# A change to a kernel

A Trainium2 kernel in Tile for eight cores. Each change is traced through the code before it is run; then its result is given, and at the end why.

## The inputs

From the reference program:

~~~python
kernel_name = 'mk_audio_tower_d1_tok_audfeat256_r4_b3420e'
~~~

The reference program's inputs, by name, type and shape, before any split over the cores:

~~~text
x: bfloat16 [64, 256, 128]
L0_tok_filt: bfloat16 [8, 128]
L0_tok_W_k: bfloat16 [1024, 64]
L0_tok_b_k: bfloat16 [64]
L0_attn_x_mix: bfloat16 [6, 64]
L0_attn_W_r: bfloat16 [64, 64]
L0_attn_W_k: bfloat16 [64, 64]
L0_attn_W_v: bfloat16 [64, 64]
L0_attn_W_o: bfloat16 [64, 64]
L0_attn_A_w: bfloat16 [64, 64]
L0_attn_B_w: bfloat16 [64, 64]
L0_attn_b_w: bfloat16 [64]
L0_attn_A_a: bfloat16 [64, 64]
L0_attn_B_a: bfloat16 [64, 64]
L0_attn_b_a: bfloat16 [64]
L0_attn_A_g: bfloat16 [64, 128]
L0_attn_B_g: bfloat16 [128, 64]
L0_attn_k_k: bfloat16 [64]
L0_attn_k_a: bfloat16 [64]
L0_attn_r_k: bfloat16 [64]
L0_attn_gn_w: bfloat16 [64]
L0_attn_gn_b: bfloat16 [64]
L0_ffn_gamma: bfloat16 [64]
L0_ffn_beta: bfloat16 [64]
L0_ffn_Wr: bfloat16 [64, 8]
L0_ffn_br: bfloat16 [8]
L0_ffn_W1: bfloat16 [8, 64, 128]
L0_ffn_b1: bfloat16 [8, 128]
L0_ffn_W2: bfloat16 [8, 128, 64]
L0_ffn_b2: bfloat16 [8, 64]
~~~

## The kernel

This version passes the check below. Parts that the changes do not touch are left out, as marked.

~~~python
import numpy as np
import ml_dtypes
import concourse.bass as bass
from concourse import mybir
F32 = mybir.dt.float32
F16 = mybir.dt.float16
BF16 = mybir.dt.bfloat16
I32 = mybir.dt.int32
U16 = mybir.dt.uint16
ACT = mybir.ActivationFunctionType
OP = mybir.AluOpType
DECAY_SCALE = -0.6065306597126334
KSH = 56.0 * float(np.log(2.0))
NLEV = 7
def _bc(ap, dim, n):
    shape = list(ap.shape)
    shape[dim] = n
    return ap.broadcast_to(shape)
def input_shard_spec():
    return {"x": (("core_a", "core_b", "hbm"), None, None)}
def _consts():
    i = np.arange(128)
    ident = np.eye(128)
    half = (i[:, None] // 64) == (i[None, :] // 64)
    cblk = np.eye(128) - half / 64.0
    tri = (i[:, None] <= i[None, :]) * 1.0
    avg2 = np.zeros((128, 2))
# ... lines 28 to 32 left out
    cdup = np.tile(c64, (2, 2))
    idup = np.tile(np.eye(64), (2, 2))
# ... lines 35 to 47 left out
def kernel(tc, ins, outs):
# ... lines 49 to 54 left out
    A = lambda n: ins["L0_attn_" + n]
    Fn = lambda n: ins["L0_ffn_" + n]
    x = ins["x"]
    SHARE = {"he0": ("big", 2), "he1": ("big", 2)}
    for a, b in (("og", "t1"), ("sqo", "sqk"), ("sqh", "sqk"), ("h2s", "asb"), ("yg", "tw"), ("repa", "rep"),
                 ("repo", "rep"), ("reph", "rep"), ("gt6", "gt"), ("gt7", "gt"), ("svb", "gt"), ("sq", "sqk"), ("repk", "sgt")):
        SHARE[a] = (b, 1)
    for j in range(8):
        SHARE[f"zs{j // 4}{j % 4}"] = ("zs", 3)
    for j, a in enumerate(("Vt", "ksb", "kf", "gsb")):
        SHARE[f"zq{j}"] = (a, 1)
    with tc.sbuf_pool(name="const", bufs=1) as cp, tc.sbuf_pool(name="work", bufs=1) as work, tc.psum_pool(
        name="ps0", bufs=3
    ) as pp0, tc.psum_pool(name="ps1", bufs=3) as pp1, tc.psum_pool(name="ps2", bufs=2) as pp2:
        pools = [pp0, pp1, pp2]
        def psq(q, shape, dt=F32):
            return pools[q].tile(shape, dt, name=f"ps{q}", tag=f"ps{q}")
        def ctile(shape, dt, name):
            return cp.tile(shape, dt, name=name)
        xtok = [ctile([128, 2, 4, 128], BF16, f"xtok{q}") for q in range(2)]
        def xload(q, eng):
            for hh in range(2):
                eng.dma_start(
                    out=xtok[q][:, hh], in_=x[4 * hh + 2 * q : 4 * hh + 2 * q + 2, :, :].flatten().rearrange("(p f) -> p f", p=128)
                )
        identb = ctile([128, 128], BF16, "identb")
        wk = ctile([128, 8, 64], BF16, "wk")
        filt = ctile([8, 128], BF16, "filt")
        cpk = ctile([128, pack.shape[1]], F16, "cpk")
        NBIG = 7
        ident, cblk, tri, ones128, blkc, cdup, idup = (cpk[:, 128 * k : 128 * k + 128] for k in range(NBIG))
        avg2f = cpk[:, 128 * NBIG : 128 * NBIG + 2]
        d8 = cpk[0:64, 128 * NBIG + 2 : 128 * NBIG + 10]
        wall = ctile([64, 8, 64], BF16, "wall")
        aat = ctile([64, 64], BF16, "aat")
        ba = ctile([64, 64], BF16, "ba")
        bsrc = ctile([64, 5, 64], BF16, "bsrc")
        mk = ctile([128, 512 + 64 * NLEV], U16, "mk")
        xload(0, nc.sync)
        nc.scalar.dma_start(out=identb[:], in_=c_id[:, :])
        nc.scalar.dma_start(out=wk[:], in_=ins["L0_tok_W_k"][:, :].rearrange("(f d) k -> d f k", f=8))
        nc.scalar.dma_start(out=filt[:], in_=ins["L0_tok_filt"][:, :])
        xload(1, nc.sync)
        nc.scalar.dma_start(out=cpk[:], in_=c_pack[:, :])
        nc.sync.dma_start(out=wall[:, 2], in_=A("W_k")[:, :])
        nc.sync.dma_start(out=wall[:, 1], in_=A("A_w")[:, :])
        nc.sync.dma_start(out=wall[:, 3], in_=A("W_v")[:, :])
        nc.sync.dma_start(out=aat[:], in_=A("A_a")[:, :])
        nc.sync.dma_start(out=ba[:], in_=A("B_a")[:, :])
        nc.sync.dma_start(out=wall[:, 0], in_=A("W_r")[:, :])
        nc.sync.dma_start(out=wall[:, 6:8], in_=A("A_g")[:, :].rearrange("k (g m) -> k g m", g=2))
        nc.sync.dma_start(out=bsrc[:, 0], in_=A("B_w")[:, :])
        nc.sync.dma_start(out=bsrc[:, 1:3], in_=A("B_g")[:, :].rearrange("(g k) m -> k g m", g=2))
        nc.sync.dma_start(out=bsrc[:, 3], in_=A("W_o")[:, :])
        nc.sync.dma_start(out=mk[:], in_=c_mask[:, :])
        NA = 9
        vrowa = ctile([NA, 128], BF16, "vrowa")
        vb = lambda ap: _bc(ap.unsqueeze(1), 1, 2)
        mix = A("x_mix")
        nc.gpsimd.dma_start(out=vrowa[0:4, :], in_=vb(mix[0:4, :]))
        nc.gpsimd.dma_start(out=vrowa[4:6, :], in_=vb(mix[3:5, :]))
        nc.gpsimd.dma_start(out=vrowa[6:8, :], in_=vb(_bc(mix[5:6, :], 0, 2)))
        nc.gpsimd.dma_start(out=vrowa[8:9, :], in_=vb(ins["L0_tok_b_k"][:].unsqueeze(0)))
        VN = [A("b_a"), A("k_k"), A("k_a"), A("r_k"), A("gn_w"), A("gn_b"), Fn("gamma"), Fn("beta")]
        NV = len(VN)
        vrow = ctile([NV, 128], BF16, "vrow")
        for k, v in enumerate(VN):
            nc.gpsimd.dma_start(out=vrow[k : k + 1, :], in_=vb(v[:].unsqueeze(0)))
        V_BA, V_KK, V_KA, V_RK, V_GW, V_GB, V_GAM, V_BET = range(NV)
        bwrow = ctile([128, 128], BF16, "bwrow")
        nc.gpsimd.dma_start(out=bwrow[:], in_=_bc(_bc(A("b_w")[:].unsqueeze(0).unsqueeze(1), 0, 128), 1, 2))
        w1 = ctile([128, 8, 128], BF16, "w1")
        w2 = ctile([128, 8, 64], BF16, "w2")
# ... lines 128 to 131 left out
        b2r = ctile([64, 64], BF16, "b2r")
        xT = [ctile([128, 2, 520], BF16, f"xT{q}") for q in range(2)]
        Asb = [work.tile([128, 4, 8, 128], F16, name=f"Asb{q}", tag=f"big_{q}", bufs=2) for q in range(2)]
        Esb = [[[ctile([128, 4, 128], F16, f"Esb{q}{hh}_{n}") for n in range(NLEV)] for hh in range(2)] for q in range(2)]
        XX = [[ctile([128, 1152], F16, f"XX{q}{hh}") for hh in range(2)] for q in range(2)]
        S0 = [ctile([128, 2, 128], BF16, f"S0{q}") for q in range(2)]
        E2 = [ctile([128, 4, 130], BF16, f"E2{q}") for q in range(2)]
        hs = [ctile([128, 2, 258], F16, f"hs{q}") for q in range(2)]
        hcp = [ctile([128, 512], F16, f"hcp{q}") for q in range(2)]
        xnb = [ctile([128, 512], F16, f"xn{q}") for q in range(2)]
        ygs_ = [ctile([128, 512], F16, f"ygs{q}") for q in range(2)]
        c2 = lambda t: t[:, 0:496].rearrange("p (a b) -> p a b", a=2)
        ysb = [[ctile([128, 4, 64], BF16, f"ysb{q}{hh}") for hh in range(2)] for q in range(2)]
        wbd = ctile([128, 2, 8, 128], F16, "wbd")
        bd = ctile([128, 5, 128], F16, "bd")
        kc = ctile([128, 2], F32, "kc")
        nc.vector.memset(xT[0][:, :, 512:520], 0.0)
        nc.vector.memset(xT[1][:, :, 512:520], 0.0)
        nc.vector.memset(kc[:, 0:1], KSH)
        nc.vector.memset(kc[:, 1:2], -KSH)
        for q in range(2):
            nc.vector.memset(hs[q][:, :, 0:1], 0.0)
        act0 = ctile([128, 1], F32, "act0")
        nc.scalar.activation(act0[:], kc[:, 0:1], ACT.Tanh)
        nc.vector.memset(wbd[:], 0.0)
        nc.vector.memset(bd[:], 0.0)
        id8 = work.tile([128, 512], F16, name="id8", tag="ygb_1", bufs=1)
        v8 = lambda t: t.rearrange("p (k i) -> p k i", i=128)
        def fill(q, hh):
            eng = nc.vector if q == 0 else nc.gpsimd
            if hh == 0 and q == 0:
                nc.vector.tensor_copy(v8(id8[:]), _bc(identb[:].unsqueeze(1), 1, 4))
            for w in range(2):
                eng.tensor_copy(XX[q][hh][:, 512 * w : 512 * w + 512], id8[:])
            if q == 1:
                for m in range(1, 4):
                    nc.gpsimd.memset(Asb[1][:, m, 4 * hh : 4 * hh + 4], 0.0)
            for n in range(NLEV):
                eng.tensor_copy(Esb[q][hh][n][:], v8(id8[:]))
        filtT = ctile([128, 8], BF16, "filtT")
        wc = ctile([128, 8, 64], F16, "wc")
        def xtrans(q):
            for hh in range(2):
                tp = psq(q, [128, 4, 128], BF16)
                for j in range(4):
                    nc.tensor.transpose(tp[:, j], xtok[q][:, hh, j], identb[:])
                dst = xT[q][:, hh, 0:512].rearrange("d (p j) -> d j p", j=4)
                if hh == 0:
                    nc.vector.tensor_copy(dst, tp[:])
                else:
                    nc.scalar.copy(dst, tp[:])
        fps = psq(1, [128, 8], BF16)
        nc.tensor.transpose(fps[:], filt[:], identb[0:8, 0:8])
        nc.vector.tensor_copy(filtT[:], fps[:])
        nc.vector.tensor_tensor(out=wc[:], in0=wk[:], in1=_bc(filtT[:].unsqueeze(2), 2, 64), op=OP.mult)
        xtrans(0)
        avg2 = ctile([128, 2], BF16, "avg2")
        vec8 = ctile([128, NA], F32, "vec8")
        h_ = [work.tile([128, 512], F16, name=f"h_{q}", tag=f"h_{q}", bufs=1) for q in range(2)]
        def conv(q):
            hp = psq(q, [128, 512])
            for hh in range(2):
                for f in range(8):
                    nc.tensor.matmul(
                        hp[64 * hh : 64 * hh + 64], lhsT=wc[:, f], rhs=xT[q][:, hh, f : f + 512],
                        start=(f == 0), stop=(f == 7),
                    )
            if q == 0:
                vps8 = psq(2, [128, NA], BF16)
                nc.tensor.transpose(vps8[:], vrowa[:], identb[0:NA, 0:NA])
                nc.vector.tensor_copy(vec8[:], vps8[:])
            nc.scalar.activation(h_[q][:], hp[:], ACT.Relu, bias=vec8[:, 8:9])
            nc.gpsimd.tensor_copy(c2(hcp[q]), h_[q][:].rearrange("p (a b) -> p a b", a=2)[:, :, 0:248])
        conv(0)
        aps = psq(2, [64, 64], BF16)
        nc.tensor.transpose(aps[:], aat[:], identb[0:64, 0:64])
        aaT = ctile([64, 64], BF16, "aaT")
        nc.scalar.copy(aaT[:], aps[:])
        abps = psq(2, [64, 64])
        nc.tensor.matmul(abps[:], lhsT=aaT[:], rhs=ba[:], start=True, stop=True)
        vcab = ctile([64, 2, 64], F16, "vcab")
        nc.scalar.copy(vcab[:, 1], abps[:])
        nc.vector.tensor_copy(avg2[:], avg2f)
        rm = ctile([64, 2], F32, "rm")
        nc.vector.reduce_sum(rm[:, 0:1], wall[:, 3], axis=mybir.AxisListType.X)
        nc.vector.tensor_scalar(rm[:, 0:1], rm[:, 0:1], -1.0 / 64, None, OP.mult)
        nc.vector.tensor_scalar(vcab[:, 0], wall[:, 3], rm[:, 0:1], None, OP.add)
        wm = ctile([64, 2, 8, 64], F16, "wm")
        for lo, hi, src in ((0, 4, wall[:, 0:4]), (4, 6, vcab[:]), (6, 8, wall[:, 6:8])):
            nc.vector.tensor_tensor(
                out=wm[:, 1, lo:hi], in0=src, in1=_bc(vec8[0:64, lo:hi].unsqueeze(2), 2, 64), op=OP.mult
            )
            nc.vector.tensor_sub(wm[:, 0, lo:hi], src, wm[:, 1, lo:hi])
        vec = ctile([128, NV], F32, "vec")
        nkk = ctile([128, 4], F32, "nkk")
        col = lambda k: vec[:, k : k + 1]
        bsf = ctile([64, 5, 64], F16, "bsf")
        rkbd = ctile([128, 128], F16, "rkbd")
        ident32 = ctile([128, 128], F32, "ident32")
        def prep1():
            for d in range(2):
                wps = psq(2, [128, 8, 64])
                nc.tensor.matmul(
                    wps[:].rearrange("p a b -> p (a b)"), lhsT=cdup[0:64], rhs=wm[:, d].rearrange("p a b -> p (a b)"),
                    start=True, stop=True,
                )
                nc.vector.tensor_copy(wbd[0:64, d, :, 0:64], wps[0:64])
                nc.scalar.copy(wbd[64:128, d, :, 64:128], wps[64:128])
        def prep2():
            vps = psq(2, [128, NV], BF16)
            nc.tensor.transpose(vps[:], vrow[:], identb[0:NV, 0:NV])
            nc.vector.tensor_copy(vec[:], vps[:])
            nc.vector.tensor_scalar(nkk[:, 0:1], col(V_KK), -1.0, None, OP.mult)
            nc.vector.tensor_scalar(nkk[:, 1:2], col(V_KA), -0.5, 1.0, OP.mult, OP.add)
            nc.vector.tensor_scalar(nkk[:, 2:3], col(V_KA), 0.5, None, OP.mult)
            nc.vector.tensor_scalar(nkk[:, 3:4], col(V_BA), 0.5, None, OP.mult)
            nc.vector.reduce_sum(rm[:, 1:2], bsrc[:, 3], axis=mybir.AxisListType.X)
            nc.vector.tensor_scalar(rm[:, 1:2], rm[:, 1:2], -1.0 / 64, None, OP.mult)
            nc.vector.tensor_copy(bsf[:, 0:4], bsrc[:, 0:4])
            nc.vector.tensor_scalar(bsf[:, 4], bsrc[:, 3], rm[:, 1:2], None, OP.add)
            bps_ = psq(2, [128, 5, 64])
            nc.tensor.matmul(
                bps_[:].rearrange("p a b -> p (a b)"), lhsT=idup[0:64], rhs=bsf[:].rearrange("p a b -> p (a b)"),
                start=True, stop=True,
            )
            nc.vector.tensor_copy(bd[0:64, :, 0:64], bps_[0:64])
            nc.scalar.copy(bd[64:128, :, 64:128], bps_[64:128])
            nc.vector.tensor_copy(ident32[:], ident)
            nc.gpsimd.tensor_scalar(rkbd[:], blkc, col(V_RK), 0.0, OP.mult, OP.add)
        for q in range(2):
            nc.gpsimd.memset(Asb[q][:, 0], 0.0)
            nc.gpsimd.memset(S0[q][:], 0.0)
            nc.gpsimd.memset(E2[q][:, :, 0:1], 2.0**56)
        for m in range(1, 4):
            nc.gpsimd.memset(Asb[0][:, m], 0.0)
        for hh in range(2):
            sl = slice(64 * hh, 64 * hh + 64)
            nc.gpsimd.dma_start(out=w1[sl], in_=Fn("W1")[:, :, :].rearrange("e d h -> d e h"))
            nc.gpsimd.dma_start(out=wr[sl], in_=Fn("Wr")[:, :])
            nc.gpsimd.memset(w1bd[64 - 64 * hh : 128 - 64 * hh, hh], 0.0)
        nc.gpsimd.dma_start(out=w2[:], in_=Fn("W2")[:, :, :].rearrange("e h d -> h e d"))
        nc.gpsimd.dma_start(out=b1r[:], in_=Fn("b1")[:, :])
        nc.gpsimd.dma_start(out=brb[:], in_=_bc(Fn("br")[:].unsqueeze(0), 0, 128))
        nc.gpsimd.dma_start(out=b2r[:], in_=_bc(Fn("b2")[:, :].unsqueeze(0), 0, 8))
        for q in range(2):
            for t in (hcp[q], xnb[q], ygs_[q]):
                nc.gpsimd.memset(t[:, 496:512], 0.0)
        ffn = []
        def ffn_prep():
            for hh in range(2):
                sl = slice(64 * hh, 64 * hh + 64)
                nc.gpsimd.tensor_scalar(w1bd[sl, hh], w1[sl], vec[sl, V_GAM : V_GAM + 1], 0.0, OP.mult, OP.add)
            betb = ctile([128, 1], BF16, "betb")
            nc.vector.tensor_copy(betb[:], col(V_BET))
            bps = psq(2, [128, 8])
            for e in range(8):
                nc.tensor.matmul(bps[:, e : e + 1], lhsT=w1[0:64, e], rhs=betb[0:64], start=True, stop=True)
            b1ps = psq(2, [128, 8], BF16)
            nc.tensor.transpose(b1ps[:], b1r[:], identb[0:8, 0:8])
            b1s = ctile([128, 8], F32, "b1s")
            nc.vector.tensor_copy(b1s[:], b1ps[:])
            b1c = ctile([128, 8], F32, "b1c")
            nc.vector.tensor_tensor(out=b1c[:], in0=bps[:], in1=b1s[:], op=OP.add)
            betf = ctile([64, 128], BF16, "betf")
            nc.vector.tensor_copy(betf[:], _bc(betb[0:64], 1, 128))
            rps = psq(2, [128, 8])
            nc.tensor.matmul(rps[:], lhsT=betf[:], rhs=wr[0:64], start=True, stop=True)
            brc = ctile([128, 8], F32, "brc")
            nc.vector.tensor_tensor(out=brc[:], in0=rps[:], in1=brb[:], op=OP.add)
            wrbd = ctile([128, 2, 8], F16, "wrbd")
            nc.gpsimd.memset(wrbd[:], 0.0)
            for hh in range(2):
                sl = slice(64 * hh, 64 * hh + 64)
                nc.gpsimd.tensor_scalar(wrbd[sl, hh], wr[sl], vec[sl, V_GAM : V_GAM + 1], 0.0, OP.mult, OP.add)
            b2p = ctile([64, 8, 64], F16, "b2p")
            nc.gpsimd.tensor_tensor(
                out=b2p[:], in0=_bc(b2r[:].unsqueeze(1), 1, 8), in1=_bc(d8.unsqueeze(2), 2, 64), op=OP.mult
            )
            ffn.append((b1c, brc, wrbd, b2p))
        def stream(q):
            def ps(shape, dt=F32):
                return psq(q, shape, dt)
            def wt(shape, dt, name):
                tag, n = SHARE.get(name, (name, 1))
                return work.tile(shape, dt, name=f"{name}_{q}", tag=f"{tag}_{q}", bufs=n)
            def rsqrt_bc(sq, scale, eps, op, nm, wide=False):
                st = ps([128, 4, 2])
                for c in range(4):
                    nc.tensor.matmul(st[:, c], lhsT=sq[:, 128 * c : 128 * c + 128], rhs=avg2[:], start=True, stop=True)
                xx = wt([128, 8], F32, "nx" + nm)
                yy = wt([128, 8], F32, "ny" + nm)
                tt = wt([128, 8], F32, "nt" + nm)
                uu = wt([128, 8], F32, "nu" + nm)
                nc.vector.tensor_scalar(xx[:], st[:].rearrange("p a b -> p (a b)"), scale, eps, OP.mult, op)
                nc.vector.tensor_scalar(yy[:].bitcast(I32), xx[:].bitcast(I32), -0.5, 1597463007.0, OP.mult, OP.add)
                nc.vector.tensor_mul(tt[:], yy[:], yy[:])
                nc.vector.tensor_mul(tt[:], tt[:], xx[:])
                nc.vector.tensor_scalar(uu[:], tt[:], 0.375, -1.25, OP.mult, OP.add)
                nc.vector.tensor_mul(uu[:], uu[:], tt[:])
                rep = wt([128, 4, 2, 64], F32 if wide else F16, "rep" + nm)
                bb = lambda t: _bc(t[:].unsqueeze(2), 2, 64)
                nc.vector.scalar_tensor_tensor(
                    rep[:].rearrange("p a b c -> p (a b) c"), bb(uu), 1.875, bb(yy), OP.add, OP.mult
                )
                bc = ps([128, 512])
                for c in range(4):
                    nc.tensor.matmul(
                        bc[:, 128 * c : 128 * c + 128], lhsT=rep[:, c].rearrange("p a b -> p (a b)"),
                        rhs=ident32[:] if wide else ident, start=True, stop=True,
                    )
                return bc
            if q == 1:
                xtrans(1)
                conv(1)
            h = h_[q]
            hc = ps([128, 512])
            nc.tensor.matmul(hc[:], lhsT=cblk, rhs=h[:], start=True, stop=True)
            sq = wt([128, 512], BF16, "sq")
            nc.scalar.activation(sq[:], hc[:], ACT.Square)
            yield
            bc = rsqrt_bc(sq, 1.0, 1e-5, OP.add, "a")
            nc.vector.tensor_tensor(
                out=hs[q][:, :, 1:257], in0=h[:].rearrange("p (a b) -> p a b", a=2),
                in1=bc[:].rearrange("p (a b) -> p a b", a=2), op=OP.mult,
            )
            yield
            def proj(k, pq=q):
                pr = psq(pq, [128, 2, 256])
                nc.tensor.matmul(pr[:], lhsT=wbd[:, 0, k], rhs=hs[q][:, :, 1:257], start=True, stop=False)
                nc.tensor.matmul(pr[:], lhsT=wbd[:, 1, k], rhs=hs[q][:, :, 0:256], start=False, stop=True)
                return pr[:].rearrange("p a b -> p (a b)")
            pw = proj(1)
            tw = wt([128, 512], F16, "tw")
            nc.scalar.activation(tw[:], pw, ACT.Tanh)
            pk = proj(2)
            ksb = wt([128, 512], F16, "ksb")
            nc.scalar.copy(ksb[:], pk)
            sqk = wt([128, 512], BF16, "sqk")
            nc.scalar.activation(sqk[:], pk, ACT.Square, scale=col(V_KK))
            p2 = ps([128, 4, 128])
            for c in range(4):
                nc.tensor.matmul(p2[:, c], lhsT=tw[:, 128 * c : 128 * c + 128], rhs=bd[:, 0], start=True, stop=False)
                nc.tensor.matmul(p2[:, c], lhsT=ones128, rhs=bwrow[:], start=False, stop=True)
            sgt = wt([128, 4, 128], F32, "sgt")
            nc.scalar.activation(sgt[:], p2[:], ACT.Tanh, scale=0.5)
            sg = wt([128, 4, 128], F16, "sg")
            nc.vector.tensor_scalar(sg[:], sgt[:], 0.5, 0.5, OP.mult, OP.add)
            cum = ps([128, 4, 128])
            for c in range(4):
                nc.tensor.matmul(cum[:, c], lhsT=sg[:, c], rhs=tri, start=True, stop=True)
            E3 = wt([128, 512], BF16, "E3")
            nc.scalar.activation(E2[q][:, :, 1:129], cum[:], ACT.Exp, bias=kc[:, 0:1], scale=DECAY_SCALE)
            nc.scalar.activation(
                E3[:], cum[:].rearrange("p a b -> p (a b)"), ACT.Exp, bias=kc[:, 1:2], scale=-DECAY_SCALE
            )
            yield
            pa = proj(5)
            ath = wt([128, 512], F16, "ath")
            nc.scalar.activation(ath[:], pa, ACT.Tanh, bias=nkk[:, 3:4], scale=0.5)
            bck = rsqrt_bc(sqk, 64.0, 1e-24, OP.max, "k", wide=True)
            kkn = wt([128, 512], F16, "kkn")
            nc.vector.scalar_tensor_tensor(kkn[:], ksb[:], nkk[:, 0:1], bck[:], OP.mult, OP.mult)
            asb = wt([128, 512], F16, "asb")
            nc.vector.tensor_scalar(asb[:], ath[:], -0.5, -0.5, OP.mult, OP.add)
            t1 = wt([128, 512], F16, "t1")
            nc.vector.tensor_scalar(t1[:], ath[:], nkk[:, 2:3], nkk[:, 1:2], OP.mult, OP.add)
            aab = wt([128, 512], F16, "aab")
            nc.vector.tensor_mul(aab[:], kkn[:], asb[:])
# ... lines 400 to 403 left out
            ar = wt([128, 4, 2, 128], BF16, "ar")
            v4 = lambda t: t.rearrange("p (a b) -> p a b", a=4)
            nc.vector.tensor_mul(bt[:], aab[:], E3[:])
            nc.vector.tensor_mul(ar[:, :, 0], v4(kkn[:]), E2[q][:, :, 0:128])
            nc.vector.tensor_mul(kt[:], kf[:], E3[:])
            pr = proj(0)
            nc.vector.tensor_mul(ar[:, :, 1], v4(pr), E2[q][:, :, 1:129])
            def pairs(m, hh, pq):
                sl = slice(64 * hh, 64 * hh + 64)
                am = psq(pq, [128, 4, 128])
                src = bt if m < 2 else kt
                for c in range(2):
                    for p in range(2):
                        cg = 2 * p + c
                        nc.tensor.matmul(
                            am[:, 2 * c + p], lhsT=src[sl, 128 * cg : 128 * cg + 128], rhs=ar[sl, cg, m % 2],
                            start=True, stop=True,
                        )
                msk = _bc(mk[:, 128 * m : 128 * m + 128].unsqueeze(1), 1, 4)
                nc.vector.copy_predicated(Asb[q][:, m, 4 * hh : 4 * hh + 4], msk, am[:])
            pairs(0, 0, q)
            pairs(0, 1, q)
            rk = wt([128, 512], F16, "rk")
            nc.vector.tensor_mul(rk[:], pr, kf[:])
            yield
            side = sidework(q, proj, (rk, bt, kt), pairs)
            aux = {}
            def level(n, hh):
                s = 1 << n
                X = XX[q][hh]
                hv = lambda t, two: t.rearrange("p (a two s) -> p a two s", two=2, s=s)[:, :, two]
                pe = ps([128, 256])
                xh = hv(X[:, 0:512], 0)
                ns = 64 // s
# ... lines 438 to 442 left out
                E = Esb[q][hh][n][:].rearrange("p k i -> p (k i)")
                msk = _bc(mk[:, 512 + 64 * n : 576 + 64 * n].unsqueeze(1), 1, 4)
                eh = hv(E, 0)
                e4 = Esb[q][hh][n][:].rearrange("p k (a two s) -> p k a two s", two=2, s=s)[:, :, :, 0]
# ... lines 447 to 449 left out
                last = n == NLEV - 1
                pxt = ps([128, 2, 256])
                xth = hv(X[:, 512:1024], 1)
                if not last:
# ... lines 454 to 463 left out
                if last:
                    nc.scalar.copy(xth, pxt[:, 1].rearrange("p (a s) -> p a s", s=s))
                else:
                    w = X[:, 0 : 2 * (512 + s)].rearrange("p (w z) -> p w z", w=2)[:, :, 0:512]
                    w = w.rearrange("p w (a two s) -> p w a two s", two=2, s=s)[:, :, :, 0]
                    nc.scalar.copy(w, pxt[:].rearrange("p w (a s) -> p w a s", s=s))
            for n in range(NLEV):
                for hh in range(2):
                    level(n, hh)
                for _ in range(2):
                    aux.update(next(side, {}))
                yield
            for d in side:
                aux.update(d)
# ... lines 478 to 550 left out
            xnf, hcf, ygf = xnb[q][:], hcp[q][:], ygs_[q][:]
            def tok(ap, j):
                return ap.rearrange("k (t j) -> k t j", j=4)[:, :, j]
            NT = 128
            heb = {}
            ypb = {}
            def z1(hh, es):
                if hh not in heb:
                    heb[hh] = wt([128, 8, 512], BF16, f"he{hh}")
                sl = slice(64 * hh, 64 * hh + 64)
                for e in es:
                    zp = ps([128, 512])
                    nc.tensor.matmul(zp[:], lhsT=w1bd[:, hh, e], rhs=xnf, start=True, stop=True)
                    nc.scalar.activation(heb[hh][:, e], zp[:], ACT.Gelu, bias=b1c[:, e : e + 1])
# ... lines 565 to 600 left out
            nc.vector.tensor_copy(wT[:], wtp[:])
            def z2(hh, j):
                sl = slice(64 * hh, 64 * hh + 64)
                if j == 0:
# ... lines 605 to 641 left out
            zq = [psq((0, 0, 0, 2)[j], [NT, 8, 64]) for j in range(4)]
            def zexp(e):
                for j in range(4):
                    nc.tensor.matmul(
                        zq[j][:, e], lhsT=tok(heb[1][:, e], j), rhs=w2[:, e], start=True, stop=True
                    )
            yq = ps([NT, 4, 64])
            sl = slice(64, 128)
            nc.tensor.matmul(
                yq[:].rearrange("p a b -> p (a b)"), lhsT=wT[:],
                rhs=b2p[:, 4:8].rearrange("p a b -> p (a b)"), start=True, stop=True,
            )
            ym = lambda j, lhsT, rhs: nc.tensor.matmul(
                yq[:, j], lhsT=lhsT, rhs=rhs, start=False, stop=True, skip_group_check=True
            )
            for e in range(4):
                zexp(e)
            zsq = [wt([NT, 8, 64], F16, f"zq{j}") for j in range(4)]
            def zmul(j, lo, hi):
                nc.vector.tensor_tensor(
                    out=zsq[j][:, lo:hi], in0=zq[j][:, lo:hi], in1=_bc(wf[:, 4 + j, lo:hi].unsqueeze(2), 2, 64),
                    op=OP.mult,
                )
            for e in range(4, 8):
                z1(1, (e,))
                j = e - 4
                ym(j, tok(hcf, j), ident[:, sl])
                ym(j, tok(ygf, j), bd[:, 3, sl])
                yield
            for j in range(4):
                zmul(j, 0, 4)
            for e in range(4, 8):
                zexp(e)
            for j in range(4):
                for e in range(4):
                    ym(j, ident[0:NT, 0:NT], zsq[j][:, e])
            for j in range(4):
                zmul(j, 4, 8)
                for e in range(4, 8):
                    ym(j, ident[0:NT, 0:NT], zsq[j][:, e])
            nc.vector.tensor_copy(ysb[q][1][0:NT], yq[:])
            yield
        def sidework(q, proj_, rk, pairs):
            def ps(shape, dt=F32):
                return psq(2, shape, dt)
            def wt(shape, dt, name):
                tag, n = SHARE.get(name, (name, 1))
                return work.tile(shape, dt, name=f"{name}_{q}", tag=f"{tag}_{q}", bufs=n)
            def proj(k):
                return proj_(k, 2)
            bt, kt = rk[1], rk[2]
            pvt = ps([128, 4, 128])
            for c in range(4):
                p, cc = divmod(c, 2)
                o = 128 * cc
                nc.tensor.matmul(pvt[:, c], lhsT=hs[q][:, p, 1 + o : 129 + o], rhs=wbd[:, 0, 4], start=True, stop=False)
                nc.tensor.matmul(pvt[:, c], lhsT=hs[q][:, p, o : 128 + o], rhs=wbd[:, 1, 4], start=False, stop=True)
            Vt = wt([128, 4, 128], F16, "Vt")
            nc.scalar.copy(Vt[:], pvt[:])
            yield {"Vt": Vt}
            pairs(2, 0, 2)
            yield {}
            pairs(2, 1, 2)
            yield {}
            tb = ps([128, 4, 128], BF16)
            for p in range(2):
                o = 256 * p
                nc.tensor.transpose(tb[:, 2 * p], bt[:, o : o + 128], identb[:])
                nc.tensor.transpose(tb[:, 2 * p + 1], kt[:, o : o + 128], identb[:])
            bk = wt([128, 4, 128], BF16, "bk")
            nc.scalar.copy(bk[:], tb[:])
            yield {"bk": bk}
            rp = ps([128, 4, 64])
            for p in range(2):
                for hh in range(2):
# ... lines 717 to 720 left out
            rsb = wt([128, 4, 64], F16, "rsb0")
            nc.scalar.copy(rsb[:], rp[:])
            yield {"rsb0": rsb}
            pairs(1, 0, 2)
            yield {}
            pairs(1, 1, 2)
            yield {}
            pairs(3, 0, 2)
            yield {}
            pairs(3, 1, 2)
            yield {}
            gl = []
            for k in (6, 7):
                pg = proj(k)
                gt = wt([128, 512], F16, f"gt{k}")
                nc.scalar.activation(gt[:], pg, ACT.Tanh, scale=0.5)
                gs = wt([128, 512], F16, f"gs{k}")
                nc.gpsimd.tensor_scalar(gs[:], gt[:], 0.5, 0.5, OP.mult, OP.add)
                gl.append(gs)
                yield {}
            gp = ps([128, 512])
            nc.tensor.matmul(gp[:], lhsT=bd[:, 1], rhs=gl[0][:], start=True, stop=False)
            nc.tensor.matmul(gp[:], lhsT=bd[:, 2], rhs=gl[1][:], start=False, stop=True)
            gsb = wt([128, 512], F16, "gsb")
            nc.scalar.copy(gsb[:], gp[:])
            ggw = wt([128, 512], F16, "ggw")
            nc.gpsimd.tensor_scalar(ggw[:], gsb[:], col(V_GW), 0.0, OP.mult, OP.add)
            yield {"ggw": ggw}
            pv = proj(3)
            vsb = wt([128, 512], F16, "vsb")
            nc.scalar.copy(vsb[:], pv)
            yield {}
            sps = ps([128, 512])
            nc.tensor.matmul(sps[:], lhsT=rkbd[:], rhs=rk[0][:], start=True, stop=True)
            sv = wt([128, 512], F16, "sv")
            nc.vector.tensor_mul(sv[:], sps[:], vsb[:])
            svb = wt([128, 512], F16, "svb")
            nc.gpsimd.tensor_scalar(svb[:], sv[:], 1.0, col(V_GB), OP.mult, OP.add)
            ygb = wt([128, 512], F16, "ygb")
            nc.gpsimd.tensor_mul(ygb[:], svb[:], gsb[:])
            yield {"ygb": ygb}
        live = [stream(0), stream(1)]
        def run(q, n):
            for _ in range(n):
                if next(live[q], None) is not None:
                    pass
        run(0, 1)
        prep1()
        run(0, 1)
        run(1, 1)
        prep2()
        run(0,1)
        fill(0, 0)
        fill(0, 1)
        run(1,1)
        run(0, 2)
        ffn_prep()
        run(1, 2)
        fill(1, 0)
        fill(1, 1)
        run(0, 3)
        run(1, 2)
        run(0, 4)
        run(1, 4)
        run(0, 4)
        run(1, 7)
        run(0, 100)
        run(1, 100)
        every = [[ctile([128, 8, 256], BF16, f"every{q}{hh}") for hh in range(2)] for q in range(2)]
        ov = out[:, :, :].rearrange("(r g s) t c -> g r (s t c)", r=8, g=4).rearrange("g r (p f) -> g p r f", p=124)
        order = [(0, 0), (0, 1), (1, 0), (1, 1)]
        with tc.collective(
            replica_groups=[list(range(8))], shared_outs=[every[q][hh][:] for q, hh in order], sems=4
        ) as cc:
            for k, (q, hh) in enumerate(order):
                cc.remote_dma_broadcast_einops(
                    every[q][hh][:], ysb[q][hh][:].rearrange("p j c -> p (j c)"), remote_sem=cc.sems[k],
                    repeat="R p f -> S p R f",
                )
            for k, (q, hh) in enumerate(order):
                cc.wait_inc(cc.sems[k], 16, acquire=[every[q][hh][:]])
        for k, (q, hh) in enumerate(order):
# ... lines 803 to 805 left out
~~~

## The check

Each version is built for the chip and then run in the instruction-level simulator with its race detector on. The run must end, and the outputs must be finite and agree with the reference within bounds. A version can fail by a data race, a semaphore race, a deadlock, NaN or inf, wrong values, a read of memory that it has not written, or a refusal by the build. The simulator fills memory that was never written with NaN and refuses most reads of bytes that still belong to an earlier tile. Tile gives a tile its slot at its first write; tiles of one tag take their slots in the order in which the code first writes them, while other ready work may be reordered; a deadlock over slots is found when the kernel is built.

## Change 1, to the kernel above

~~~diff
--- before.py
+++ after.py
@@ -180,64 +180,137 @@
                     nc.vector.tensor_copy(dst, tp[:])
                 else:
                     nc.scalar.copy(dst, tp[:])
-        fps = psq(1, [128, 8], BF16)
-        nc.tensor.transpose(fps[:], filt[:], identb[0:8, 0:8])
-        nc.vector.tensor_copy(filtT[:], fps[:])
-        nc.vector.tensor_tensor(out=wc[:], in0=wk[:], in1=_bc(filtT[:].unsqueeze(2), 2, 64), op=OP.mult)
-        xtrans(0)
+        def wtq(q, shape, dt, name):
+            tag, n = SHARE.get(name, (name, 1))
+            return work.tile(shape, dt, name=f"{name}_{q}", tag=f"{tag}_{q}", bufs=n)
+        reps = {}
+        def rs_stats(q, sq, nm):
+            st = psq(q, [128, 4, 2])
+            for c in range(4):
+                nc.tensor.matmul(st[:, c], lhsT=sq[:, 128 * c : 128 * c + 128], rhs=avg2[:], start=True, stop=True)
+            return st
+        def rs_steps(q, st, scale, eps, op, nm, wide=False):
+            xx = wtq(q, [128, 8], F32, "nx" + nm)
+            yy = wtq(q, [128, 8], F32, "ny" + nm)
+            tt = wtq(q, [128, 8], F32, "nt" + nm)
+            uu = wtq(q, [128, 8], F32, "nu" + nm)
+            rep = wtq(q, [128, 4, 2, 64], F32 if wide else F16, "rep" + nm)
+            reps[q, nm] = rep
+            bb = lambda t: _bc(t[:].unsqueeze(2), 2, 64)
+            V = nc.vector
+            return [
+                lambda: V.tensor_scalar(xx[:], st[:].rearrange("p a b -> p (a b)"), scale, eps, OP.mult, op),
+                lambda: V.tensor_scalar(yy[:].bitcast(I32), xx[:].bitcast(I32), -0.5, 1597463007.0, OP.mult, OP.add),
+                lambda: V.tensor_mul(tt[:], yy[:], yy[:]),
+                lambda: V.tensor_mul(tt[:], tt[:], xx[:]),
+                lambda: V.tensor_scalar(uu[:], tt[:], 0.375, -1.25, OP.mult, OP.add),
+                lambda: V.tensor_mul(uu[:], uu[:], tt[:]),
+                lambda: V.scalar_tensor_tensor(
+                    rep[:].rearrange("p a b c -> p (a b) c"), bb(uu), 1.875, bb(yy), OP.add, OP.mult
+                ),
+            ]
+        def rs_bcast(q, nm, wide=False):
+            rep = reps[q, nm]
+            bc = psq(q, [128, 512])
+            for c in range(4):
+                nc.tensor.matmul(
+                    bc[:, 128 * c : 128 * c + 128], lhsT=rep[:, c].rearrange("p a b -> p (a b)"),
+                    rhs=ident32[:] if wide else ident, start=True, stop=True,
+                )
+            return bc
         avg2 = ctile([128, 2], BF16, "avg2")
         vec8 = ctile([128, NA], F32, "vec8")
         h_ = [work.tile([128, 512], F16, name=f"h_{q}", tag=f"h_{q}", bufs=1) for q in range(2)]
-        def conv(q):
-            hp = psq(q, [128, 512])
-            for hh in range(2):
-                for f in range(8):
-                    nc.tensor.matmul(
-                        hp[64 * hh : 64 * hh + 64], lhsT=wc[:, f], rhs=xT[q][:, hh, f : f + 512],
-                        start=(f == 0), stop=(f == 7),
-                    )
-            if q == 0:
-                vps8 = psq(2, [128, NA], BF16)
-                nc.tensor.transpose(vps8[:], vrowa[:], identb[0:NA, 0:NA])
-                nc.vector.tensor_copy(vec8[:], vps8[:])
-            nc.scalar.activation(h_[q][:], hp[:], ACT.Relu, bias=vec8[:, 8:9])
-            nc.gpsimd.tensor_copy(c2(hcp[q]), h_[q][:].rearrange("p (a b) -> p a b", a=2)[:, :, 0:248])
-        conv(0)
-        aps = psq(2, [64, 64], BF16)
-        nc.tensor.transpose(aps[:], aat[:], identb[0:64, 0:64])
         aaT = ctile([64, 64], BF16, "aaT")
-        nc.scalar.copy(aaT[:], aps[:])
-        abps = psq(2, [64, 64])
-        nc.tensor.matmul(abps[:], lhsT=aaT[:], rhs=ba[:], start=True, stop=True)
         vcab = ctile([64, 2, 64], F16, "vcab")
-        nc.scalar.copy(vcab[:, 1], abps[:])
-        nc.vector.tensor_copy(avg2[:], avg2f)
         rm = ctile([64, 2], F32, "rm")
-        nc.vector.reduce_sum(rm[:, 0:1], wall[:, 3], axis=mybir.AxisListType.X)
-        nc.vector.tensor_scalar(rm[:, 0:1], rm[:, 0:1], -1.0 / 64, None, OP.mult)
-        nc.vector.tensor_scalar(vcab[:, 0], wall[:, 3], rm[:, 0:1], None, OP.add)
         wm = ctile([64, 2, 8, 64], F16, "wm")
-        for lo, hi, src in ((0, 4, wall[:, 0:4]), (4, 6, vcab[:]), (6, 8, wall[:, 6:8])):
-            nc.vector.tensor_tensor(
-                out=wm[:, 1, lo:hi], in0=src, in1=_bc(vec8[0:64, lo:hi].unsqueeze(2), 2, 64), op=OP.mult
-            )
-            nc.vector.tensor_sub(wm[:, 0, lo:hi], src, wm[:, 1, lo:hi])
         vec = ctile([128, NV], F32, "vec")
         nkk = ctile([128, 4], F32, "nkk")
         col = lambda k: vec[:, k : k + 1]
         bsf = ctile([64, 5, 64], F16, "bsf")
         rkbd = ctile([128, 128], F16, "rkbd")
         ident32 = ctile([128, 128], F32, "ident32")
-        def prep1():
-            for d in range(2):
-                wps = psq(2, [128, 8, 64])
+        def conv_mm(q, hp, lo, hi):
+            for k in range(lo, hi):
+                hh, f = divmod(k, 8)
                 nc.tensor.matmul(
-                    wps[:].rearrange("p a b -> p (a b)"), lhsT=cdup[0:64], rhs=wm[:, d].rearrange("p a b -> p (a b)"),
-                    start=True, stop=True,
+                    hp[64 * hh : 64 * hh + 64], lhsT=wc[:, f], rhs=xT[q][:, hh, f : f + 512],
+                    start=(f == 0), stop=(f == 7),
                 )
-                nc.vector.tensor_copy(wbd[0:64, d, :, 0:64], wps[0:64])
-                nc.scalar.copy(wbd[64:128, d, :, 64:128], wps[64:128])
-        def prep2():
+        def relu(q, hp):
+            nc.scalar.activation(h_[q][:], hp[:], ACT.Relu, bias=vec8[:, 8:9])
+            nc.gpsimd.tensor_copy(c2(hcp[q]), h_[q][:].rearrange("p (a b) -> p a b", a=2)[:, :, 0:248])
+        def center(q):
+            hc = psq(q, [128, 512])
+            nc.tensor.matmul(hc[:], lhsT=cblk, rhs=h_[q][:], start=True, stop=True)
+            sq = wtq(q, [128, 512], BF16, "sq")
+            nc.scalar.activation(sq[:], hc[:], ACT.Square)
+            return sq
+        def hsmul(q, bc):
+            nc.vector.tensor_tensor(
+                out=hs[q][:, :, 1:257], in0=h_[q][:].rearrange("p (a b) -> p a b", a=2),
+                in1=bc[:].rearrange("p (a b) -> p a b", a=2), op=OP.mult,
+            )
+        def wmul(lo, hi, src):
+            nc.vector.tensor_tensor(
+                out=wm[:, 1, lo:hi], in0=src, in1=_bc(vec8[0:64, lo:hi].unsqueeze(2), 2, 64), op=OP.mult
+            )
+            nc.vector.tensor_sub(wm[:, 0, lo:hi], src, wm[:, 1, lo:hi])
+        def wprod(d):
+            wps = psq(2, [128, 8, 64])
+            nc.tensor.matmul(
+                wps[:].rearrange("p a b -> p (a b)"), lhsT=cdup[0:64], rhs=wm[:, d].rearrange("p a b -> p (a b)"),
+                start=True, stop=True,
+            )
+            return wps
+        def wstore(d, wps):
+            nc.vector.tensor_copy(wbd[0:64, d, :, 0:64], wps[0:64])
+            nc.scalar.copy(wbd[64:128, d, :, 64:128], wps[64:128])
+        ET = mybir.EngineType
+        with tc.manual_schedule(engines={ET.PE, ET.Activation, ET.DVE}):
+            xtrans(0)
+            fps = psq(1, [128, 8], BF16)
+            nc.tensor.transpose(fps[:], filt[:], identb[0:8, 0:8])
+            nc.vector.tensor_copy(filtT[:], fps[:])
+            xtrans(1)
+            nc.vector.tensor_tensor(out=wc[:], in0=wk[:], in1=_bc(filtT[:].unsqueeze(2), 2, 64), op=OP.mult)
+            hp0 = psq(0, [128, 512])
+            conv_mm(0, hp0, 0, 16)
+            vps8 = psq(2, [128, NA], BF16)
+            nc.tensor.transpose(vps8[:], vrowa[:], identb[0:NA, 0:NA])
+            nc.vector.tensor_copy(vec8[:], vps8[:])
+            relu(0, hp0)
+            aps = psq(2, [64, 64], BF16)
+            nc.tensor.transpose(aps[:], aat[:], identb[0:64, 0:64])
+            nc.scalar.copy(aaT[:], aps[:])
+            nc.vector.tensor_copy(avg2[:], avg2f)
+            nc.vector.reduce_sum(rm[:, 0:1], wall[:, 3], axis=mybir.AxisListType.X)
+            nc.vector.tensor_scalar(rm[:, 0:1], rm[:, 0:1], -1.0 / 64, None, OP.mult)
+            nc.vector.tensor_scalar(vcab[:, 0], wall[:, 3], rm[:, 0:1], None, OP.add)
+            wmul(0, 4, wall[:, 0:4])
+            hp1 = psq(1, [128, 512])
+            conv_mm(1, hp1, 0, 3)
+            sq0 = center(0)
+            abps = psq(2, [64, 64])
+            nc.tensor.matmul(abps[:], lhsT=aaT[:], rhs=ba[:], start=True, stop=True)
+            nc.scalar.copy(vcab[:, 1], abps[:])
+            conv_mm(1, hp1, 3, 7)
+            st0 = rs_stats(0, sq0, "a")
+            stp = rs_steps(0, st0, 1.0, 1e-5, OP.add, "a")
+            wmul(6, 8, wall[:, 6:8])
+            wmul(4, 6, vcab[:])
+            for f in stp:
+                f()
+            w0 = wprod(0)
+            w1_ = wprod(1)
+            conv_mm(1, hp1, 7, 11)
+            bc0 = rs_bcast(0, "a")
+            wstore(0, w0)
+            hsmul(0, bc0)
+            wstore(1, w1_)
+            conv_mm(1, hp1, 11, 16)
+            relu(1, hp1)
             vps = psq(2, [128, NV], BF16)
             nc.tensor.transpose(vps[:], vrow[:], identb[0:NV, 0:NV])
             nc.vector.tensor_copy(vec[:], vps[:])
@@ -257,7 +330,13 @@
             nc.vector.tensor_copy(bd[0:64, :, 0:64], bps_[0:64])
             nc.scalar.copy(bd[64:128, :, 64:128], bps_[64:128])
             nc.vector.tensor_copy(ident32[:], ident)
-            nc.gpsimd.tensor_scalar(rkbd[:], blkc, col(V_RK), 0.0, OP.mult, OP.add)
+        nc.gpsimd.tensor_scalar(rkbd[:], blkc, col(V_RK), 0.0, OP.mult, OP.add)
+        def ln1(q):
+            sq = center(q)
+            st = rs_stats(q, sq, "a")
+            for f in rs_steps(q, st, 1.0, 1e-5, OP.add, "a"):
+                f()
+            hsmul(q, rs_bcast(q, "a"))
         for q in range(2):
             nc.gpsimd.memset(Asb[q][:, 0], 0.0)
             nc.gpsimd.memset(S0[q][:], 0.0)
@@ -315,46 +394,11 @@
                 tag, n = SHARE.get(name, (name, 1))
                 return work.tile(shape, dt, name=f"{name}_{q}", tag=f"{tag}_{q}", bufs=n)
             def rsqrt_bc(sq, scale, eps, op, nm, wide=False):
-                st = ps([128, 4, 2])
-                for c in range(4):
-                    nc.tensor.matmul(st[:, c], lhsT=sq[:, 128 * c : 128 * c + 128], rhs=avg2[:], start=True, stop=True)
-                xx = wt([128, 8], F32, "nx" + nm)
-                yy = wt([128, 8], F32, "ny" + nm)
-                tt = wt([128, 8], F32, "nt" + nm)
-                uu = wt([128, 8], F32, "nu" + nm)
-                nc.vector.tensor_scalar(xx[:], st[:].rearrange("p a b -> p (a b)"), scale, eps, OP.mult, op)
-                nc.vector.tensor_scalar(yy[:].bitcast(I32), xx[:].bitcast(I32), -0.5, 1597463007.0, OP.mult, OP.add)
-                nc.vector.tensor_mul(tt[:], yy[:], yy[:])
-                nc.vector.tensor_mul(tt[:], tt[:], xx[:])
-                nc.vector.tensor_scalar(uu[:], tt[:], 0.375, -1.25, OP.mult, OP.add)
-                nc.vector.tensor_mul(uu[:], uu[:], tt[:])
-                rep = wt([128, 4, 2, 64], F32 if wide else F16, "rep" + nm)
-                bb = lambda t: _bc(t[:].unsqueeze(2), 2, 64)
-                nc.vector.scalar_tensor_tensor(
-                    rep[:].rearrange("p a b c -> p (a b) c"), bb(uu), 1.875, bb(yy), OP.add, OP.mult
-                )
-                bc = ps([128, 512])
-                for c in range(4):
-                    nc.tensor.matmul(
-                        bc[:, 128 * c : 128 * c + 128], lhsT=rep[:, c].rearrange("p a b -> p (a b)"),
-                        rhs=ident32[:] if wide else ident, start=True, stop=True,
-                    )
-                return bc
-            if q == 1:
-                xtrans(1)
-                conv(1)
+                f = rs_stats(q, sq, nm)
+                for step in rs_steps(q, f, scale, eps, op, nm, wide):
+                    step()
+                return rs_bcast(q, nm, wide)
             h = h_[q]
-            hc = ps([128, 512])
-            nc.tensor.matmul(hc[:], lhsT=cblk, rhs=h[:], start=True, stop=True)
-            sq = wt([128, 512], BF16, "sq")
-            nc.scalar.activation(sq[:], hc[:], ACT.Square)
-            yield
-            bc = rsqrt_bc(sq, 1.0, 1e-5, OP.add, "a")
-            nc.vector.tensor_tensor(
-                out=hs[q][:, :, 1:257], in0=h[:].rearrange("p (a b) -> p a b", a=2),
-                in1=bc[:].rearrange("p (a b) -> p a b", a=2), op=OP.mult,
-            )
-            yield
             def proj(k, pq=q):
                 pr = psq(pq, [128, 2, 256])
                 nc.tensor.matmul(pr[:], lhsT=wbd[:, 0, k], rhs=hs[q][:, :, 1:257], start=True, stop=False)
@@ -764,15 +808,10 @@
             for _ in range(n):
                 if next(live[q], None) is not None:
                     pass
-        run(0, 1)
-        prep1()
-        run(0, 1)
-        run(1, 1)
-        prep2()
         run(0,1)
         fill(0, 0)
         fill(0, 1)
-        run(1,1)
+        ln1(1)
         run(0, 2)
         ffn_prep()
         run(1, 2)
~~~

### Trace

1. Hunks in order.
 - Hunk 1 removes `conv`, `prep1` and the old straight-line setup. It adds `wtq`, `reps`, `rs_stats`, `rs_steps`, `rs_bcast`, `conv_mm`, `relu`, `center`, `hsmul`, `wmul`, `wprod`, `wstore`. It also adds a block `with tc.manual_schedule(engines={ET.PE, ET.Activation, ET.DVE}):` touching tags ps0, ps1, ps2, `sqk_0`, `rep_0`, `n?a_0`, and tiles `xT`, `wc`, `vec8`, `h_`, `wm`, `vcab`, `wbd`, `hs[0]`. The body of `prep2` becomes the tail of that block.
 - Hunk 2 moves `rkbd` out of the block and adds `ln1(q)`.
 - Hunk 3 replaces `rsqrt_bc` by calls to the helpers and removes the first two phases (and two yields) of `stream`.
 - Hunk 4 removes three early `run` calls, `prep1()` and `prep2()`, and replaces `run(1,1)` by `ln1(1)`.

2. Does fixing the order of three engines close a cycle through ps0 (3 slots)? First writes in order: two `tp` of `xtrans(0)`, `hp0`, `hc`, `st0`, `bc0`. `hc` takes the slot of the first `tp`, whose reader is the DVE copy to `xT[0]`, issued at the top. `st0` takes the second `tp`'s slot, read by `nc.scalar.copy(dst, tp[:])`, also at the top. `bc0` takes `hp0`'s slot, read by `relu(0, hp0)`, which stands before `center(0)`. Each release stands earlier in the text than the write needing it. Closed.

3. ps1 (3 slots): `fps`, two `tp` of `xtrans(1)`, then `hp1`. By plain rotation the tiles are `fps`=0, `tp`=1, 2, and `hp1`=0 again. Its first matmul waits for `nc.vector.tensor_copy(filtT[:], fps[:])`, which is before `xtrans(1)`. `ln1(1)` later takes `hc`, `st`, bc; these wait on the `xT[1]` copies and `relu(1, hp1)`, all in the block. Nothing loops back.

4. ps2 (2 slots): `vps8`, `aps`, `abps`, `w0`, `w1_`, `vps`, `bps_`.
 - `abps` needs `vec8`'s copy: earlier.
 - `w0` needs `nc.scalar.copy(aaT[:], aps[:])`: earlier.
 - `w1_` needs `nc.scalar.copy(vcab[:, 1], abps[:])`: earlier, and two live tiles (`w0`, `w1_`) fit two slots.
 - `vps` needs both halves of `wstore(0, w0)`: earlier.
 - `bps_` needs `wstore(1, w1_)`: earlier.
 All seven first writes are on PE in that text order, so slot order and program order agree.

5. Cross-engine data order inside the block: does any engine wait for an instruction written after it?
 - `wc` on DVE needs `filtT`, earlier on DVE; `conv_mm(0, hp0, 0, 16)` needs `wc` and `xT[0]`, earlier.
 - `relu(0)` on ACT needs `vec8` and `hp0`, both earlier.
 - PE `hc` needs ACT `relu(0)`. PE `abps` needs ACT `aaT`. PE `st0` needs ACT Square and DVE `avg2`. All come earlier.
 - DVE `wmul(4, 6, vcab[:])` needs `vcab[:, 0]` (DVE) and `vcab[:, 1]` (ACT), earlier.
 - `wprod(0)` and `wprod(1)` need all of `wm[:, 0]` and `wm[:, 1]`. The ranges 0:4, 6:8 and 4:6 are each written by `wmul` before, covering 0..7.
 - `bc0` needs `rep`, the last of the seven steps in `for f in stp`.
 Every edge points backward in the text, so a fixed order on three engines is acyclic. The Pool copy in `relu` only reads `h_` and writes `hcp`; nothing in the block waits on it.

6. Does splitting the `conv_mm(1, ...)` calls damage accumulation? The calls cover k = 0..2, 3..6, 7..10, 11..15: sixteen terms. `divmod(k, 8)` gives hh=0,f=0 at k=0; hh=0,f=7 at k=7; hh=1,f=0 at k=8; hh=1,f=7 at k=15. `start=(f == 0)` holds at k=0 and k=8 only. The Trainium skill's PSUM page says a first matmul clears the bits of its bank on the quadrants it writes. k=0 writes partitions 0–63 and k=8 writes 64–127, so neither clears the other. The matmuls in between (`hc`, `abps`, `st0`, `w0`, `w1_`) are in other live tiles and therefore other banks. The sums survive.

7. Work slots. `wtq` uses the same `SHARE` lookup and the same names as `wt`. `sq` goes to tag `sqk_q` with one buffer, and `repa` to `rep_q`. For q=0 `sq0` is written in the block and read by `rs_stats`; the next tenant, `sqk`, comes in `stream(0)`. For q=1 `sq` is written in `ln1(1)`, which stands before `run(1, 2)`, the first step of `stream(1)` with its `sqk`. `repk` still follows `sgt` in tag `sgt_q`: the latter's reader `sg` precedes it in the phase before. The `rs_steps` tiles are only named before the lambdas run; slots come at first write, in step order. No inversion.

8. Closures. The lambdas bind `st`, `xx`, `yy`, `tt`, `uu`, `rep` of one call of `rs_steps`; each call has its own frame, so no late-binding mix. `reps[q, nm]` is set in `rs_steps` and read by `rs_bcast` with the same key. `avg2`, `ident32`, `wm`, `vec8` are bound before any call. For `wide=True`, `rep` is F32 and rhs is `ident32[:]`, as in the removed text. Arithmetic is term-for-term the same.

9. Removed setup in `stream`: who writes `hs[q]` before `proj`? `hs[0]`: column 0 by the memset, 1:257 by `hsmul(0, bc0)` in the block. `hs[1]`: `hsmul` in `ln1(1)`, before the first `next` of `stream(1)`. `xT[1]` columns 512:520 keep their memset. `xtrans(1)` writes the rest, both before `conv_mm(1, ...)`. `wbd`: memset, then `wstore` for d=0 and 1. `vec`, `nkk`, `bd`, `ident32` are filled in the block before `run(0,1)`. In printed lines the remaining stream uses no removed local; lines 478 to 550 are left out, so their names cannot be checked.

10. Yield accounting. Two yields left `stream`. For q=0 the removed `run(0, 1)` twice matched those, and `run(0,1)` now reaches the `E3` yield as before. For q=1 the removed `run(1, 1)` and the replaced `run(1,1)` match. `run(1, 2)` then begins at `proj(1)` as before. The `fill` calls keep their places: `fill(0, ·)` before the first levels of stream 0, `fill(1, ·)` after `run(1, 2)`. Order is preserved.

11. Operand legality and neighbours. The PSUM reads by `wstore`, `hsmul` and the first rs step are one PSUM input each on DVE, or ACT reads. `hsmul` has `h_` in SBUF and `bc` in PSUM. Pool's `rkbd` reads `blkc` and `col(V_RK)`, both SBUF, and is dedented only; its `vec` writer precedes it. DVE and ACT both read `w0` and `w1_` in one bank, but Tile serialises same-bank accesses of different engines. SBUF growth: no new tile in `const` or `work`. `ET.PE`, `ET.Activation`, `ET.DVE` and `manual_schedule` itself are builder features.

12. Weighing. No fault follows from the printed lines. The riskiest new access is `w1_ = wprod(1)` taking a second ps2 bank while `w0` is still unread, under fixed engine order. It is closed by `nc.scalar.copy(vcab[:, 1], abps[:])`, which frees that bank before it, with `wstore(0, w0)` freeing the other before `vps`. Residual doubt lies in the scheduling construct and left-out stream lines. The forecast is that the version passes.

Verdict before the run: it passes the check (chance of passing: 86 in 100).

### Result

The version passed the check.

## Why change 1 passed

A near version read memory that it had not written, or went out of bounds:

~~~text
concourse.bass_interp.WorkerFailure: Worker process crashed during simulation: 1 (exit code 1), 2 (exit code 1), 3 (exit code 1), 4 (exit code 1), 5 (exit code 1), 6 (exit code 1), 7 (exit code 1), 8 (exit code 1)
Worker 1 raised RuntimeError: Attempt to read data for sbuf tensor XX10_196 (id: 61) accessed memory that's uninitialized
(The other workers' errors are in this exception's `raised`, and on stderr.)
~~~

From that version to this one:

~~~diff
--- before.py
+++ after.py
@@ -810,8 +810,7 @@
                     pass
         run(0,1)
-        ln1(1)
         fill(0, 0)
         fill(0, 1)
-        run(1,1)
+        ln1(1)
         run(0, 2)
         ffn_prep()
~~~

It could most easily have broken at the count of `next` calls on `stream(1)`. The change takes two yields out of `stream`, so each stream must lose exactly two advances. Before, stream 1 got `run(1, 1)`, `run(1,1)` and `run(1, 2)`, four in all, ahead of `fill(1, 0)`. Now it gets only `run(1, 2)`. The first advance ends at the yield after `E3`, the second at the yield after `rk`. `fill(1, 0)` and `fill(1, 1)` then write `XX[1]` and `Esb[1]`, and only a later `run(1, 2)` reaches `level(0, 0)`.

The near version kept `run(1,1)` after `fill(0, 1)`. With `run(1, 2)` that made three advances before `fill(1, 0)`, so the third entered `level(0, 0)`, which takes `X = XX[q][hh]` and `xh = hv(X[:, 0:512], 0)` before anything in the code had written it. The message names `XX10_196`, which is `XX` for q=1, hh=0; the exact reading instruction is not named and is likely among the left-out lines of `level`. The deciding rule comes from the stated check: memory never written may as a rule not be read. The near version also placed `ln1(1)` before `fill(0, 0)`; that shift does not account for the message.

Stream 0 holds likewise: `run(0,1)`, both `fill(0, ·)`, then `run(0, 2)`, whose second advance reaches its first level.

On a chip. No chip run of this version is shown, and a pass in the simulator leaves that open.

The trace in hindsight. Step 10 decided it: it matched the two lost yields to two lost advances per stream and placed `fill(1, ·)` after `run(1, 2)`. It did not spell out that one advance more would read `XX[1][0]`.

Step 6 has one incomplete list: "The matmuls in between (`hc`, `abps`, `st0`, `w0`, `w1_`)" leaves out `bc0`, issued between `conv_mm(1, hp1, 7, 11)` and `conv_mm(1, hp1, 11, 16)`. It is a ps0 tile, so the conclusion stands. The sixteen terms (3+4+4+5) and the seven ps2 tiles recount correctly.

The pass settles the doubts of steps 9, 11 and 12 for the simulator: the left-out lines 478 to 550 need no removed local, and the build accepts `manual_schedule` here.

To carry over. When a yield is taken out of a generator driven by counted `next` calls, recount the advances of each stream up to every initialisation made between those calls, here `fill(1, ·)` before the first `level` of stream 1.
